# Attention pipeline rescheduled: score halves split across periods, PSUM banks for scores and row maxima reassigned

A Trainium2 kernel in raw Bass, reviewed for correctness before it was run.

## The reference

~~~python
import numpy as np
import jax
import jax.numpy as jnp
def _softmax(x, axis=-1):
    return jax.nn.softmax(x, axis=axis)
def _gelu(x):
    return jax.nn.gelu(x, approximate=True)
def _silu(x):
    return jax.nn.silu(x)
def _sigmoid(x):
    return jax.nn.sigmoid(x)
def _layernorm(x, axis=-1, eps=1e-05):
    m = jnp.mean(x, axis=axis, keepdims=True)
    v = jnp.var(x, axis=axis, keepdims=True)
    return (x - m) / jnp.sqrt(v + eps)
def _scatter_add(tgt, idx, src, axis=0):
    return tgt.at[idx].add(src)
def _segment_sum(src, seg, n):
    return jax.ops.segment_sum(src, seg, n)
kernel_name = 'mk_macaron_d1_jaxref_r8_55cd96'
def setup_inputs(seed: int=0):
    np.random.seed(seed)
    _w = jnp.asarray
    def _L0_attn_setup():
        import jax, jax.numpy as jnp
        import numpy as np
        DIM = 128
        HEADS = 16
        DIM_HEAD = 64
        NUM_FREQS = 16
        INNER = HEADS * DIM_HEAD
        def rotate_half(x):
            x1 = x[..., ::2]
            x2 = x[..., 1::2]
            return jnp.concatenate((-x2, x1), axis=-1)
        def rope_fourier_cache(seq_len, head_dim, num_freqs):
            freqs = 10000.0 ** (-jnp.arange(0, head_dim, 2, dtype=jnp.float32) / head_dim)
            pos = jnp.arange(seq_len, dtype=jnp.float32)[:, None]
            angles = pos * freqs
            sin = jnp.sin(angles)
            cos = jnp.cos(angles)
            sin = jnp.stack([sin, sin], axis=-1).reshape(seq_len, head_dim)
            cos = jnp.stack([cos, cos], axis=-1).reshape(seq_len, head_dim)
            ffreqs = jnp.arange(1, num_freqs + 1, dtype=jnp.float32)
            p = jnp.arange(seq_len, dtype=jnp.float32)[:, None]
            fourier = jnp.concatenate([jnp.sin(p * ffreqs), jnp.cos(p * ffreqs)], axis=-1)
            return (sin, cos, fourier)
        key = jax.random.key(seed)
        ks = jax.random.split(key, 6)
        b, n = (4, 256)
        x = jax.random.normal(ks[0], (b, n, DIM), dtype=jnp.float32)
        w_qkv = jax.random.normal(ks[1], (3 * INNER, DIM), dtype=jnp.float32) * DIM ** (-0.5)
        w_fproj = jax.random.normal(ks[2], (DIM_HEAD, 2 * NUM_FREQS), dtype=jnp.float32) * (2 * NUM_FREQS) ** (-0.5)
        b_fproj = jax.random.normal(ks[3], (DIM_HEAD,), dtype=jnp.float32) * 0.02
        w_out = jax.random.normal(ks[4], (DIM, INNER), dtype=jnp.float32) * INNER ** (-0.5)
        b_out = jax.random.normal(ks[5], (DIM,), dtype=jnp.float32) * 0.02
        return {'x': x, 'w_qkv': w_qkv, 'w_fproj': w_fproj, 'b_fproj': b_fproj, 'w_out': w_out, 'b_out': b_out}
    _L0_attn_in = _L0_attn_setup()
    def _L0_ffn_setup():
        import math
        import jax, jax.numpy as jnp
        import numpy as np
        B, S, H = (4, 256, 128)
        E, K, I = (8, 2, 128)
        NSH = 2
        CF, RSF = (1.25, 1.0)
        key = jax.random.key(seed)
        ks = jax.random.split(key, 8)
        w = lambda k, sh: jax.random.normal(k, sh, dtype=jnp.float32) * 0.02
        return {'hidden_states': jax.random.normal(ks[0], (B, S, H), dtype=jnp.float32), 'gate_w': w(ks[1], (E, H)), 'we_gate': w(ks[2], (E, I, H)), 'we_up': w(ks[3], (E, I, H)), 'we_down': w(ks[4], (E, H, I)), 'ws_gate': w(ks[5], (NSH * I, H)), 'ws_up': w(ks[6], (NSH * I, H)), 'ws_down': w(ks[7], (H, NSH * I))}
    _L0_ffn_in = _L0_ffn_setup()
    _d = {'L0_attn_x': _L0_attn_in['x'], 'L0_attn_w_qkv': _L0_attn_in['w_qkv'], 'L0_attn_w_fproj': _L0_attn_in['w_fproj'], 'L0_attn_b_fproj': _L0_attn_in['b_fproj'], 'L0_attn_w_out': _L0_attn_in['w_out'], 'L0_attn_b_out': _L0_attn_in['b_out'], 'L0_ffn_gate_w': _L0_ffn_in['gate_w'], 'L0_ffn_we_gate': _L0_ffn_in['we_gate'], 'L0_ffn_we_up': _L0_ffn_in['we_up'], 'L0_ffn_we_down': _L0_ffn_in['we_down'], 'L0_ffn_ws_gate': _L0_ffn_in['ws_gate'], 'L0_ffn_ws_up': _L0_ffn_in['ws_up'], 'L0_ffn_ws_down': _L0_ffn_in['ws_down']}
    _x0 = _d['L0_attn_x']
    _d['L0_attn_x'] = jax.random.normal(jax.random.fold_in(jax.random.key(seed), 1), (8, 512, 128), dtype=_x0.dtype)
    del _x0
    return _d
def reference(L0_attn_x, L0_attn_w_qkv, L0_attn_w_fproj, L0_attn_b_fproj, L0_attn_w_out, L0_attn_b_out, L0_ffn_gate_w, L0_ffn_we_gate, L0_ffn_we_up, L0_ffn_we_down, L0_ffn_ws_gate, L0_ffn_ws_up, L0_ffn_ws_down):
    def _L0_attn_ref(x, w_qkv, w_fproj, b_fproj, w_out, b_out):
        import jax, jax.numpy as jnp
        import numpy as np
        DIM = 128
        HEADS = 16
        DIM_HEAD = 64
        NUM_FREQS = 16
        INNER = HEADS * DIM_HEAD
        def rotate_half(x):
            x1 = x[..., ::2]
            x2 = x[..., 1::2]
            return jnp.concatenate((-x2, x1), axis=-1)
        def rope_fourier_cache(seq_len, head_dim, num_freqs):
            freqs = 10000.0 ** (-jnp.arange(0, head_dim, 2, dtype=jnp.float32) / head_dim)
            pos = jnp.arange(seq_len, dtype=jnp.float32)[:, None]
            angles = pos * freqs
            sin = jnp.sin(angles)
            cos = jnp.cos(angles)
            sin = jnp.stack([sin, sin], axis=-1).reshape(seq_len, head_dim)
            cos = jnp.stack([cos, cos], axis=-1).reshape(seq_len, head_dim)
            ffreqs = jnp.arange(1, num_freqs + 1, dtype=jnp.float32)
            p = jnp.arange(seq_len, dtype=jnp.float32)[:, None]
            fourier = jnp.concatenate([jnp.sin(p * ffreqs), jnp.cos(p * ffreqs)], axis=-1)
            return (sin, cos, fourier)
        b, n, _ = x.shape
        scale = DIM_HEAD ** (-0.5)
        qkv = x @ w_qkv.T
        q, k, v = jnp.split(qkv, 3, axis=-1)
        def to_heads(t):
            return t.reshape(b, n, HEADS, DIM_HEAD).transpose(0, 2, 1, 3)
        q, k, v = (to_heads(q), to_heads(k), to_heads(v))
        sin, cos, fourier = rope_fourier_cache(n, DIM_HEAD, NUM_FREQS)
        fenc = fourier @ w_fproj.T + b_fproj
        fenc = fenc[None, None]
        q = q * cos + rotate_half(q) * sin + fenc
        k = k * cos + rotate_half(k) * sin + fenc
        dots = jnp.einsum('bhid,bhjd->bhij', q, k) * scale
        attn = jax.nn.softmax(dots, axis=-1)
        out = jnp.einsum('bhij,bhjd->bhid', attn, v)
        out = out.transpose(0, 2, 1, 3).reshape(b, n, INNER)
        return out @ w_out.T + b_out
    def _L0_ffn_ref(hidden_states, gate_w, we_gate, we_up, we_down, ws_gate, ws_up, ws_down):
        import math
        import jax, jax.numpy as jnp
        import numpy as np
        B, S, H = (4, 256, 128)
        E, K, I = (8, 2, 128)
        NSH = 2
        CF, RSF = (1.25, 1.0)
        orig_shape = hidden_states.shape
        x = hidden_states.reshape(-1, H)
        N = x.shape[0]
        logits = x.astype(jnp.float32) @ gate_w.astype(jnp.float32).T
        scores = jax.nn.softmax(logits, axis=-1)
        topk_w, topk_idx = jax.lax.top_k(scores, K)
        topk_w = topk_w / (topk_w.sum(-1, keepdims=True) + 1e-20) * RSF
        capacity = math.ceil(CF * N * K / E)
        flat = topk_idx.reshape(-1)
        one_hot = jax.nn.one_hot(flat, E, dtype=jnp.int32)
        pos = jnp.cumsum(one_hot, axis=0) - 1
        pos_tok = jnp.take_along_axis(pos, flat[:, None], axis=1)[:, 0]
        keep = (pos_tok < capacity).reshape(N, K)
        topk_w = topk_w * keep.astype(topk_w.dtype)
        comb = jnp.zeros((N, E), jnp.float32).at[jnp.arange(N)[:, None], topk_idx].add(topk_w)
        g = jnp.einsum('nh,eih->nei', x, we_gate)
        u = jnp.einsum('nh,eih->nei', x, we_up)
        eo = jnp.einsum('nei,ehi->neh', jax.nn.silu(g) * u, we_down)
        y = jnp.einsum('neh,ne->nh', eo, comb)
        sh = jax.nn.silu(x @ ws_gate.T) * (x @ ws_up.T) @ ws_down.T
        return (y + sh).reshape(orig_shape)
    x = L0_attn_x
    x = x + 0.5 * _L0_ffn_ref(_layernorm(x, axis=-1), L0_ffn_gate_w, L0_ffn_we_gate, L0_ffn_we_up, L0_ffn_we_down, L0_ffn_ws_gate, L0_ffn_ws_up, L0_ffn_ws_down)
    x = x + _L0_attn_ref(_layernorm(x, axis=-1), L0_attn_w_qkv, L0_attn_w_fproj, L0_attn_b_fproj, L0_attn_w_out, L0_attn_b_out)
    x = x + 0.5 * _L0_ffn_ref(_layernorm(x, axis=-1), L0_ffn_gate_w, L0_ffn_we_gate, L0_ffn_we_up, L0_ffn_we_down, L0_ffn_ws_gate, L0_ffn_ws_up, L0_ffn_ws_down)
    return x
_drawn_inputs = setup_inputs
def setup_inputs(seed=0):
    import zlib
    import numpy as np
    out = dict(_drawn_inputs(seed))
    spreads = {}
    factors = {'L0_attn_b_fproj': 8.0,
     'L0_ffn_gate_w': 8.0,
     'L0_ffn_we_gate': 8.0,
     'L0_ffn_we_up': 8.0,
     'L0_ffn_we_down': 8.0,
     'L0_ffn_ws_gate': 7.103,
     'L0_ffn_ws_up': 7.023,
     'L0_ffn_ws_down': 7.053,
     'L0_attn_b_out': 2.684}
    for name, (base, spread) in spreads.items():
        noise = np.random.default_rng([zlib.crc32(name.encode()), seed]).standard_normal(out[name].shape)
        drawn = base * np.exp(spread * noise) if base else spread * noise
        out[name] = jnp.asarray(drawn.astype(out[name].dtype))
    for name, factor in factors.items():
        out[name] = (out[name] * factor).astype(out[name].dtype)
    return out
~~~

## The kernel before

This version passed the check below.

Parts that the change does not touch are left out, as marked.

~~~python
from contextlib import ExitStack
import concourse.bass as bass
from concourse import mybir
F32 = mybir.dt.float32
F32R = mybir.dt.float32r
BF16 = mybir.dt.bfloat16
I32 = mybir.dt.int32
ALU = mybir.AluOpType
ACT = mybir.ActivationFunctionType
AX = mybir.AxisListType
P = 128
B, T, D = 8, 512, 128
TT = T // P
HEADS, DH = 16, 64
INNER = HEADS * DH
PAIRS = HEADS // 2
NF = 32
E, NSH, TOPK = 8, 2, 2
GROUPS = NSH + E
CAPACITY = -(-5 * B * T * TOPK // (4 * E))
EPS = 1e-5
QSCALE = DH ** -0.5
QK = 2
NH = 4
SETS = 3
RSQRT_MAGIC = 0x5F3759DF
NEWTON = 3
LN_STAGES = 7 + 3 * NEWTON
CB = 2
CT = CB * TT
CHUNKS = B // CB
WINDOW = CB * GROUPS
HALF_E = E // 2
PART = 5
GATE_ROWS = 2 * CB * E
LAG = 3
REST_AT = 1
TOKENS_AT, FRONT_AT = (4, 5), (6, 7)
LOGITS_AT, EXPS_AT, POSITIONS_AT, SHARES_AT = 8, 10, 14, 16
NORM_AT = {1: range(0, 4), 2: range(4, 10), 3: range(10, 16)}
ROUTE_AT = {9: range(0, 4), 10: range(4, 8), 11: range(8, 13), 12: range(13, 19), 13: range(19, 22), 14: range(22, 23), 15: range(23, 24)}
FIRST_ROUTE_AT = {0: range(4, 12), 1: range(12, 19), 2: range(19, 22), 3: range(22, 24)}
JOIN_NORM_AT = {46: (0,), 47: (1, 2), 48: (3, 4, 5), 49: (6, 7), 50: (8, 9), 51: (10, 11), 53: (12, 13), 54: (14, 15)}
JOIN_TOKENS_AT, JOIN_FRONTS_AT, JOIN_LOGITS_AT = 61, 62, 63
FOURIER_AT = 17
# ... lines 46 to 49 left out
UNITS = ffn_units()
FIRST_EXPERT, FIRST_DOWN = CB * NSH, 11
DOWN_AT = [max(i + LAG, FIRST_DOWN + (i - FIRST_EXPERT) // 2 if 0 <= i - FIRST_EXPERT < E else 0)
# ... lines 53 to 64 left out
def macaron(nc, x, w_gate_up, w_down, gate_t, w_qk, w_v, w_out, b_out, fproj, bproj,
            rope, fourier, consts, consts_b, codes, rows, out):
    with ExitStack() as ctx:
        def sb(name, shape, dt=F32):
            return ctx.enter_context(nc.sbuf_tensor(name, shape, dt))
        def sem(name):
            return ctx.enter_context(nc.semaphore(name))
# ... lines 72 to 92 left out
        LATER = (B - 1) * TT
# ... lines 94 to 135 left out
        den_d = nc.dram_tensor("den_d", (B * PAIRS, 4, T // 2), F32).ap()
        rec_d = nc.dram_tensor("rec_d", (B * PAIRS, 2, T), F32).ap()
# ... lines 138 to 143 left out
        share_d = [nc.dram_tensor(f"share_{n}", (CHUNKS, CB, TT, E, P), F32).ap() for n in range(2)]
        bproj_s = sb("bproj_s", [P, 1])
        banks = ctx.enter_context(nc.psum_tensor("banks", [P, 8, T], F32))
# ... lines 147 to 194 left out
        def setup_dve(dve):
            nc.vector.memset(ones_b[:], 1.0).then_inc(consts_ready, 1)
            nc.vector.memset(gate_hl[:].bitcast(F32), 0.0).then_inc(consts_ready, 1)
            nc.vector.memset(neg_max[:], 0.0).then_inc(consts_ready, 1)
            nc.vector.memset(ones_f[:], 1.0).then_inc(consts_ready, 1)
            nc.vector.memset(ones_r[:].bitcast(F32), 1.0).then_inc(consts_ready, 1)
# ... lines 201 to 259 left out
        def ffn(tag, last, share_d, follow=None):
# ... lines 261 to 265 left out
            G, U, Y = (bank[0], bank[1]), (bank[2], bank[3]), (bank[4], bank[5])
            XT, LP = bank[6], bank[7]
# ... lines 268 to 275 left out
            N = len(UNITS)
# ... lines 277 to 317 left out
            def pe(pe, ahead=None):
                def front(b):
                    if last and b == CB:
                        pe.wait_ge(att["den_copied"], att["ys"])
                    if b == 1:
                        pe.wait_ge(s["xn_first"], 1)
                    else:
                        pe.wait_ge(s["xn_ready"], max(b, 1))
                    if b >= CB:
                        pe.wait_ge(s["x_lo_ready"], b)
# ... lines 328 to 383 left out
                def transpose_y(b):
# ... lines 385 to 388 left out
                    if last and b == 0:
                        pe.wait_ge(att["y_done"], att["ys"])
                    if not last and b == 1:
                        pe.wait_ge(fenc_ready, 1)
# ... lines 393 to 454 left out
            def act(act, ahead=None):
# ... lines 456 to 469 left out
                def copy_logits(c):
                    act.wait_ge(s["logits_t"], c + 1)
                    at_least(act, s["logits"], c)
                    nc.scalar.activation(log_t[0:GATE_ROWS], logits_bank(c)[0:GATE_ROWS], ACT.Copy).then_inc(s["logits_copied"], 1)
                def exponentials(c):
                    act.wait_ge(s["shifted"], c + 1)
                    nc.scalar.activation(exps, shifted, ACT.Exp).then_inc(s["exps"], 1)
                def copy_shares(c):
                    act.wait_ge(s["turned"], c + 1)
# ... lines 479 to 535 left out
            def dve(dve, ahead=None):
# ... lines 537 to 539 left out
                per_tile = lambda ap: ap.unsqueeze(1).broadcast_to([P, CT, E])
                def norm(n, c):
                    if n == 0:
                        at_least(dve, s["xn_ready"], CB * c - 1)
# ... lines 544 to 550 left out
                def route(n, c):
# ... lines 552 to 566 left out
                    elif n == 4:
                        dve.wait_ge(s["exps"], c + 1)
                        routed.mark(reduce(first, exps, AX.X, ALU.add))
                    elif n == 5:
# ... lines 571 to 575 left out
                    elif n in (8, 14):
                        routed.mark(tt(equal, probs if n == 8 else others, per_e(best[:, n // 14]), ALU.is_equal))
                    elif n in (9, 15):
                        routed.mark(tt(equal, equal, per_tile(code[:]), ALU.mult))
                    elif n in (10, 16):
                        routed.mark(reduce(top, equal, AX.X, ALU.max))
                    elif n in (11, 17):
                        routed.mark(tt(chosen[:, n // 17], equal, per_e(top), ALU.is_equal))
                    elif n == 12:
                        routed.mark(stt(others, chosen[:, 0], -4.0, probs, ALU.mult, ALU.add))
                    elif n == 18:
                        tt(mask_b[:], chosen[:, 0], chosen[:, 1], ALU.add).then_inc(s["masks"], 1)
                        routed.mark(tt(first, best[:, 0], best[:, 1], ALU.add))
                    elif n == 19:
                        dve.wait_ge(s["masks"], c + 1)
                        routed.mark(tt(others, probs, mask_b[:], ALU.mult))
                        routed.mark(reduce(tile_n[:], mask_b[:].rearrange("p t e -> p e t"), AX.X, ALU.add))
                        routed.mark(ts(rest, first, 1e-20, None, ALU.add))
                    elif n == 20:
# ... lines 595 to 597 left out
                    elif n == 22:
                        dve.wait_ge(s["pos"], c + 1)
                        routed.mark(tt(count[:], count[:], tile_n[:], ALU.add))
                        stt(comb_w[:, now, :], before_it, float(CAPACITY), others, ALU.is_lt, ALU.mult)\
                            .then_inc(s["routed"], 1)
                    else:
                        routed.mark(nc.vector.tensor_copy(count_b[:], count[:]))
                def x_low(b):
# ... lines 606 to 622 left out
                def period(i):
# ... lines 624 to 634 left out
                    if c < CHUNKS:
                        for n in NORM_AT.get(q, ()):
                            norm(n, c)
                        for n in ROUTE_AT.get(q, ()):
                            route(n, c)
# ... lines 640 to 643 left out
                def norm_first(stages):
                    for n in stages:
                        if n == 0:
                            routed.mark(nc.vector.memset(count[:], 0.0))
                            routed.mark(nc.vector.memset(count_b[:], 0.0))
                        norm(n, 0)
                steps.eng = routed.eng = dve
                if ahead in JOIN_NORM_AT:
# ... lines 652 to 723 left out
        def attention():
            s = {n: sem(f"att_{n}") for n in (
                "xn_ready", "xt_ps", "x_hi_ready", "x_lo_ready", "k_ps", "qk_ps", "roped",
                "turned", "with_fourier", "k_sum", "q_sum", "k_high", "q_high", "low", "v_ps", "v_ready",
                "max_ps", "maxes", "shift_ps", "shift_ready", "scores", "probs", "o_ps", "o_copied",
                "den_ps", "den_copied", "den_out", "den_in", "rec_ready", "rec_out", "o_ready",
                "y_ps", "y_done", "bias_added", "early_roped", "norms", "first_applied", "first_sum", "early_norm")}
            rec_in = (sem("att_rec_in0"), sem("att_rec_in1"))
            SA, SB, M2 = (banks[:, i:i + 2, :] for i in (0, 2, 4))
            S = (SA, SB, SB, SA)
            O, W = bank[6], bank[7]
            KQ, MT, XT = SA, SB[:, 0, 0:P], SB[:, 1, :]
            OWN = (slice(0, DH), slice(DH, P))
            Q, K = 0, 1
            N = B * PAIRS
            HALF = T // 2
            W_ALL = 3 + PAIRS + 2
            FILL_FROM = -2 * PAIRS
            EARLY_NORM_AT = {0: range(0, 4), 1: range(4, 7), 2: range(7, 10), 3: range(10, 13), 4: range(13, 16)}
            EARLY_FRONT, EARLY_K, EARLY_Q = 5, 7, 8
            PERIODS = range(-3, N)
            STATS_AT, SMALL_AT = (-2, -1), (0, 1, 2, 3)
# ... lines 746 to 750 left out
            def value_tile(p):
                n = p + 3
                return (n // (2 * TT), n // TT % 2, n % TT) if 0 <= n < B * 2 * TT else None
            def front_at(p):
                return (p + 4) // PAIRS if (p + 4) % PAIRS == 0 and 1 <= (p + 4) // PAIRS < B else None
            def qk_high(act, b):
                act.wait_ge(in_att, 16 * 6)
# ... lines 758 to 791 left out
            def early_dve(dve, k):
# ... lines 793 to 803 left out
                if k == EARLY_FRONT:
                    x_low(dve, 0, W)
                for at, part, done in ((EARLY_K, K, "early_roped"), (EARLY_Q, Q, "roped")):
                    if k == at:
                        dve.wait_ge(s["k_ps" if part == K else "qk_ps"], 1)
                        nc.vector.tensor_tensor(turn[:, 0, part], W, rope_t[:, 0, :], ALU.mult)
                        nc.vector.tensor_tensor(side[:, part], W, rope_t[:, 1, :], ALU.mult).then_inc(s[done], 1)
# ... lines 811 to 823 left out
            def pe(pe, tail=None):
                def values(p):
                    b, half, t = value_tile(p)
                    cols, tok = slice(half * T, (half + 1) * T), slice(t * P, (t + 1) * P)
                    if p == PERIODS[0]:
                        pe.wait_ge(w_lo_ready, W_ALL)
                        pe.wait_ge(s["roped"], 1)
                    pe.wait_ge(s["x_lo_ready"], b + 1)
                    at_least(pe, s["v_ready"], p + 3)
                    at_least(pe, s["den_copied"], p - 1)
                    for n, (a, w) in enumerate(((x2_hi, v_hi), (x2_lo, v_hi), (x2_hi, v_lo))):
                        ins = nc.tensor.matmul(W, a[:, b % 2, tok], w[:, cols], start=(n == 0), stop=(n == 2))
                    ins.then_inc(s["v_ps"], 1)
                def project_both(g, p):
                    pe.wait_ge(s["x_lo_ready"], g // PAIRS + 1)
                    pe.wait_ge(s["roped"], g)
                    at_least(pe, s["probs"], p * TT + 1)
                    project(g, K, KQ[:, K, :])
                    project(g, Q, KQ[:, Q, :]).then_inc(s["qk_ps"], 1)
                def maxima(g, qt):
                    if qt == 0:
                        pe.wait_ge(s["k_high"], g + 1)
                        pe.wait_ge(s["q_high"], g + 1)
                    at_least(pe, s["maxes"], g * TT + qt)
                    for h in range(2):
                        ins = nc.tensor.matmul(M2[:, h, :], qk_h[OWN[h], g % SETS, Q, qt * P:(qt + 1) * P],
                                               qk_h[OWN[h], g % SETS, K, :], start=True, stop=True)
                    ins.then_inc(s["max_ps"], 1)
                def turn_maxima(g, p):
                    pe.wait_ge(s["maxes"], (g + 1) * TT)
                    at_least(pe, s["probs"], p * TT + 2)
                    nc.tensor.transpose(MT, neg_max[:, g % 2, :], ident[:]).then_inc(s["shift_ps"], 1)
                def scores(g, kt):
                    n = g * TT + kt
                    if kt == 0:
                        pe.wait_ge(s["low"], g + 1)
                    if kt == 0:
                        at_least(pe, s["probs"], n)
                    if kt == 2:
                        pe.wait_ge(s["probs"], n)
                        pe.wait_ge(s["shift_ready"], min(g + 2, N))
                        pe.wait_ge(s["x_lo_ready"], min((g + 4) // PAIRS + 1, B))
                    if kt == 3:
                        pe.wait_ge(s["roped"], min(g + 4, N))
                    keys = slice(kt * P, (kt + 1) * P)
                    for i, (k, q) in enumerate(((qk_h, qk_h), (qk_h, qk_l), (qk_l, qk_h))):
                        for h in range(2):
                            nc.tensor.matmul(S[kt][:, h, :], k[OWN[h], g % SETS, K, keys],
                                             q[OWN[h], g % SETS, Q, :], start=(i == 0), stop=False)
                    if kt == 0:
                        pe.wait_ge(s["shift_ready"], g + 1)
                    for h in range(2):
                        ins = nc.tensor.matmul(S[kt][:, h, :], ones_r[OWN[h], :], shift[OWN[h], g % 2, :],
                                               start=False, stop=True)
                    ins.then_inc(s["scores"], 1)
                def apply_v(g, kt):
                    if kt == 0:
                        pe.wait_ge(s["probs"], (g + 1) * TT)
                        pe.wait_ge(s["v_ready"], min(g + TT, B * 2 * TT))
                        at_least(pe, s["o_copied"], g)
                        at_least(pe, s["y_done"], g - 2)
                    for h in range(2):
                        n = 2 * (g % PAIRS) + h
                        ins = nc.tensor.matmul(O[OWN[h], :], v_all[:, kt, n * DH:(n + 1) * DH],
                                               pt[:, g % 2, kt, h * T:(h + 1) * T], start=(kt == 0), stop=(kt == TT - 1))
                    if kt == 1:
                        ins.then_inc(s["first_applied"], 1)
                    if kt == TT - 1:
                        ins.then_inc(s["o_ps"], 1)
                def denominators(g, p):
                    pe.wait_ge(s["v_ready"], min(p + 4, B * 2 * TT))
                    at_least(pe, s["den_copied"], g)
                    pe.wait_ge(s["first_sum"], g + 1)
                    for n, kt in enumerate((2, 3, 0)):
                        for h in range(2):
                            for a in range(2):
                                c, first = 32 * (2 * h + a), h * T + a * HALF
                                ins = nc.tensor.matmul(W[c:c + 32, 0:HALF], ones_f[:],
                                                       pt[:, g % 2, kt, first:first + HALF], start=(n == 0), stop=(n == 2))
                    ins.then_inc(s["den_ps"], 1)
                def project_out(g, p):
                    pe.wait_ge(s["o_ready"], g + 1)
                    pe.wait_ge(s["o_copied"], min(p, N))
                    at_least(pe, s["y_done"], g)
                    for t in range(TT):
                        ins = nc.tensor.matmul(O[:, t * P:(t + 1) * P], o_t[:, g % 2, t * P:(t + 1) * P],
                                               wo[:, g % PAIRS, :], start=True, stop=True)
                    ins.then_inc(s["y_ps"], 1)
                def period(p):
                    new, ahead, nxt, last = p + 3, p + 2, p + 1, p - 1
                    if exists(nxt):
                        maxima(nxt, 2)
                    if exists(p):
                        scores(p, 0)
                        scores(p, 1)
                    if exists(nxt):
                        maxima(nxt, 3)
                    if p == JOIN_LOGITS_AT:
                        ffn2["tensor"](pe, "logits")
                    if exists(last):
                        for kt in range(TT):
                            apply_v(last, kt)
                    if p == JOIN_LOGITS_AT:
                        ffn2["tensor"](pe, "turn")
                    if exists(nxt):
                        turn_maxima(nxt, p)
                    if p == JOIN_FRONTS_AT:
                        ffn2["tensor"](pe, "fronts")
                    if front_at(p) is not None:
                        pe.wait_ge(s["xn_ready"], front_at(p))
                        at_least(pe, s["probs"], p * TT + 2)
                        front(front_at(p), XT)
                    if exists(new) and new > 0:
                        project_both(new, p)
                    if value_tile(p):
                        values(p)
                    if exists(p - 3):
                        project_out(p - 3, p)
                    if exists(ahead):
                        maxima(ahead, 0)
                    if exists(p):
                        scores(p, 2)
                        scores(p, 3)
                    if exists(ahead):
                        maxima(ahead, 1)
                    if exists(last):
                        denominators(last, p)
                if tail is None:
                    pe.wait_ge(ffn1["x_done"], B)
                    for p in PERIODS:
                        period(p)
                    for kt in range(TT):
                        apply_v(N - 1, kt)
                elif tail == 0:
                    project_out(N - 3, N)
                    denominators(N - 1, N)
                elif tail == 5:
                    project_out(N - 2, N)
                elif tail == 10:
                    project_out(N - 1, N)
            def act(act, tail=None):
# ... lines 965 to 967 left out
                def values(p):
                    b, half, t = value_tile(p)
                    act.wait_ge(s["v_ps"], p + 4)
                    at_least(act, s["o_ps"], (b - 1) * PAIRS + (half + 1) * TT)
                    nc.scalar.activation(v_all[:, t, half * T:(half + 1) * T], W, ACT.Copy).then_inc(s["v_ready"], 1)
                def exponentials(g, kt):
                    act.wait_ge(s["scores"], g * TT + kt + 1)
                    if kt == 0:
                        at_least(act, s["den_ps"], g - 1)
                    nc.scalar.activation(pt[:, g % 2, kt, :], S[kt].rearrange("p h q -> p (h q)"),
                                         ACT.Exp, scale=QSCALE).then_inc(s["probs"], 1)
                def high(g, part, summed, done):
                    act.wait_ge(summed, g + 1)
                    nc.scalar.activation(qk_h[:, g % SETS, part], turn[:, g % 2, part], ACT.Copy).then_inc(done, 1)
                def normalise_tokens(b):
                    act.wait_ge(s["norms"], 1)
# ... lines 984 to 989 left out
                def copy_o(g):
                    act.wait_ge(s["o_ps"], g + 1)
                    at_least(act, s["o_ready"], g - 1)
                    nc.scalar.activation(o_raw[:, g % 2], O, ACT.Copy).then_inc(s["o_copied"], 1)
                def copy_den(g):
                    act.wait_ge(s["den_ps"], g + 1)
                    at_least(act, s["den_out"], 16 * g)
                    nc.scalar.activation(den_rows[:, 0:HALF], W[:, 0:HALF], ACT.Copy).then_inc(s["den_copied"], 1)
                def period(p):
                    ahead, last = p + 2, p - 1
                    if exists(p):
                        exponentials(p, 0)
                        exponentials(p, 1)
                    if exists(ahead):
                        high(ahead, K, s["k_sum"], s["k_high"])
                        high(ahead, Q, s["q_sum"], s["q_high"])
                    if p == JOIN_LOGITS_AT:
                        ffn2["scalar"](act, "logits")
                    if exists(last):
                        copy_o(last)
                    if p == JOIN_TOKENS_AT:
                        ffn2["scalar"](act, "tokens")
                    if p == JOIN_FRONTS_AT:
                        ffn2["scalar"](act, "high")
                    if front_at(p) is not None:
                        x_high(front_at(p))
                    if value_tile(p):
                        values(p)
                    if exists(p):
                        exponentials(p, 2)
                        exponentials(p, 3)
                    if front_at(p + 1) is not None:
                        normalise_tokens(front_at(p + 1))
                    if exists(last):
                        copy_den(last)
                    if p == JOIN_LOGITS_AT:
                        ffn2["scalar"](act, "exps")
                if tail is None:
                    for p in PERIODS:
                        period(p)
                    copy_o(N - 1)
                elif tail == 0:
                    copy_den(N - 1)
            def dve(dve, tail=None):
                def rope(g):
                    dve.wait_ge(s["qk_ps"], g + 1)
                    at_least(dve, s["low"], g - 1)
                    dve.wait_ge(s["turned"], 64 * g)
                    for to, part in ((turn[:, g % 2], 0), (side[:], 1)):
                        ins = nc.vector.tensor_tensor(to, KQ, rope_t[:, part:part + 1, :].broadcast_to([P, QK, T]), ALU.mult)
                    ins.then_inc(s["roped"], 1)
                def maxima(g, qt):
                    dve.wait_ge(s["max_ps"], g * TT + qt + 1)
                    if qt == 0:
                        at_least(dve, s["shift_ps"], g - 1)
                    nc.vector.tensor_reduce(neg_max[:, g % 2, qt::DH], M2, AX.X, ALU.max,
                                            negate=True).then_inc(s["maxes"], 1)
                def spread_maxima(g):
                    dve.wait_ge(s["shift_ps"], g + 1)
                    at_least(dve, s["scores"], (g - 1) * TT)
                    nc.vector.tensor_tensor(shift[:, g % 2, :].rearrange("p (t q) -> p t q", t=TT),
                                            MT.unsqueeze(1).broadcast_to([P, TT, P]),
                                            own_rows[:].unsqueeze(2).broadcast_to([P, TT, P]),
                                            ALU.mult).then_inc(s["shift_ready"], 1)
                def reciprocals(g):
                    dve.wait_ge(s["den_in"], 16 * (g + 1))
                    at_least(dve, s["rec_out"], 16 * (g - 1))
                    nc.vector.reciprocal(rec_c[:, g % 2], den_c[:]).then_inc(s["rec_ready"], 1)
                def residual(g):
                    dve.wait_ge(s["y_ps"], g + 1)
                    dve.wait_ge(s["bias_added"], g // PAIRS + 1)
                    xb = x_tok[:, g // PAIRS].rearrange("p t d -> p (t d)")
                    nc.vector.tensor_tensor(xb, O, xb, ALU.add).then_inc(s["y_done"], 1)
                    dve.wait_ge(s["y_done"], g + 1)
                steps = Steps(dve, dve_step["att"])
                later = lambda t: x_tok[:, 1 + t // TT, t % TT, :]
# ... lines 1066 to 1069 left out
                def small_steps(p, i):
                    n = len(SMALL_AT) * SMALL_AT.index(p) + i
                    if n < LN_STAGES - 2:
                        norm_small(steps, n + 1, LATER)
                    elif n == LN_STAGES - 2:
                        steps.wait()
                        nc.vector.scalar_tensor_tensor(shift_all[:], mean_all[:], -1.0, rs_all[:], ALU.mult,
                                                       ALU.mult).then_inc(s["norms"], 1)
                def norm(p, i):
                    if p in SMALL_AT:
                        small_steps(p, i)
                def period(p):
                    new, ahead, nxt, last = p + 3, p + 2, p + 1, p - 1
                    if exists(nxt):
                        maxima(nxt, 2)
                    norm(p, 0)
                    if exists(nxt):
                        maxima(nxt, 3)
                    if p in STATS_AT:
                        statistics(p)
                    norm(p, 1)
                    if exists(p - 2):
                        reciprocals(p - 2)
                    norm(p, 2)
                    if p in JOIN_NORM_AT:
                        ffn2["vector"](dve, p)
                    if exists(nxt):
                        spread_maxima(nxt)
                    if p == JOIN_TOKENS_AT:
                        ffn2["vector"](dve, "tokens")
                    if p == JOIN_FRONTS_AT:
                        ffn2["vector"](dve, "low")
                    if front_at(p) is not None:
                        x_low(dve, front_at(p), XT)
                    if exists(new) and new > 0:
                        rope(new)
                    norm(p, 3)
                    if exists(ahead):
                        maxima(ahead, 0)
                        maxima(ahead, 1)
                    if exists(p - 3):
                        residual(p - 3)
                    if p == JOIN_LOGITS_AT:
                        ffn2["vector"](dve, "route")
                assert LN_STAGES == len(SMALL_AT) * 4
                if tail is None:
                    dve.wait_ge(ffn1["x_done"], B)
                    for p in PERIODS:
                        period(p)
# ... lines 1119 to 1127 left out
            def pool(pool):
                def fourier_part(g, part, roped, n):
                    pool.wait_ge(roped, g + 1)
                    nc.gpsimd.tensor_tensor(turn[:, g % 2, part], turn[:, g % 2, part], fenc[:],
                                            ALU.add).then_inc(s["with_fourier"], 1)
# ... lines 1133 to 1137 left out
                def low(g, part, high):
                    pool.wait_ge(high, g + 1)
                    return nc.gpsimd.tensor_tensor(qk_l[:, g % SETS, part], turn[:, g % 2, part], qk_h[:, g % SETS, part],
                                                   ALU.subtract)
                def first_sum(g):
                    pool.wait_ge(s["first_applied"], g + 1)
                    nc.gpsimd.tensor_tensor(pt[:, g % 2, 0, :], pt[:, g % 2, 0, :], pt[:, g % 2, 1, :],
                                            ALU.add).then_inc(s["first_sum"], 1)
                def normalise(g):
                    pool.wait_ge(rec_in[g % 2], 32 * (g // 2 + 1))
                    pool.wait_ge(s["o_copied"], g + 1)
# ... lines 1149 to 1151 left out
                def bias(b):
                    if b:
                        pool.wait_ge(s["xn_ready"], b)
                    nc.gpsimd.tensor_tensor(x_tok[:, b], x_tok[:, b], bo[:].unsqueeze(1).broadcast_to([P, TT, D]),
                                            ALU.add).then_inc(s["bias_added"], 1)
                def period(p):
                    new, ahead = p + 3, p + 2
                    if exists(p) and p % PAIRS == 1:
                        bias(p // PAIRS)
                    if exists(ahead):
                        turned_part(ahead, K, s["k_sum"], 1)
                        turned_part(ahead, Q, s["q_sum"], 2)
                    if exists(p - 3):
                        normalise(p - 3)
                    if exists(ahead):
                        low(ahead, K, s["k_high"])
                        low(ahead, Q, s["q_high"]).then_inc(s["low"], 1)
                    if exists(p - 1):
                        first_sum(p - 1)
                    if exists(new):
                        fourier_part(new, K, s["roped"], 1)
                        fourier_part(new, Q, s["roped"], 2)
                pool.wait_ge(fenc_ready, 1)
                pool.wait_ge(ffn1["x_done"], B)
                for p in PERIODS:
                    period(p)
                normalise(N - 3)
                first_sum(N - 1)
                normalise(N - 2)
                normalise(N - 1)
            def sync(sp, tail=False):
                half = DH // 2
                def turn_partitions(g):
                    sp.wait_ge(s["roped"], g + 1)
                    at_least(sp, s["q_sum"], g)
                    for h in range(2):
                        for a in range(2):
                            first = h * DH + a * half
                            sp.dma_start(side_turned[first:first + half],
                                         side[h * DH + 1 - a:(h + 1) * DH:2]).then_inc(s["turned"], 16)
                def reciprocals_out(g):
                    sp.wait_ge(s["rec_ready"], g + 1)
                    sp.dma_start(rec_d[g].rearrange("h (a p c) -> p h a c", a=2, p=P), rec_c[:, g % 2]).then_inc(s["rec_out"], 16)
                def reciprocals_in(g):
                    sp.wait_ge(s["rec_out"], 16 * (g + 1))
                    at_least(sp, s["o_ready"], g - 1)
                    for h in range(2):
                        sp.dma_start(rec_all[h * DH:(h + 1) * DH, g % 2],
                                     rec_d[g, h:h + 1].broadcast_to([DH, T])).then_inc(rec_in[g % 2], 16)
                def den_in(g):
                    sp.wait_ge(s["den_copied"], g + 1)
                    at_least(sp, s["rec_ready"], g)
                    sp.dma_start(den_d[g], den_rows[0:P:32, 0:HALF]).then_inc(s["den_out"], 16)
                    sp.wait_ge(s["den_out"], 16 * (g + 1))
                    sp.dma_start(den_c[:].rearrange("p h a c -> p (h a) c"),
                                 den_d[g].rearrange("r (p c) -> p r c", p=P)).then_inc(s["den_in"], 16)
                if tail:
                    reciprocals_out(N - 1)
                    reciprocals_in(N - 1)
                    return
                for p in PERIODS:
                    if exists(p - 2):
                        reciprocals_out(p - 2)
                        reciprocals_in(p - 2)
                    if exists(p + 3):
                        turn_partitions(p + 3)
                    if exists(p - 1):
                        den_in(p - 1)
                reciprocals_out(N - 2)
                reciprocals_in(N - 2)
                den_in(N - 1)
            return dict(tensor=pe, scalar=act, vector=dve, gpsimd=pool, sync=sync, y_done=s["y_done"], ys=N,
                        xt_ps=s["xt_ps"], den_ps=s["den_ps"], den_copied=s["den_copied"],
                        early=dict(tensor=early_pe, scalar=early_act, vector=early_dve))
        att = attention()
        ffn1 = ffn("f1", False, share_d[0], follow=att["early"])
        ffn2 = ffn("f2", True, share_d[1])
        @block.sync
        def _(sp):
            setup_sync(sp)
            ffn1["sync"](sp)
            att["sync"](sp)
            ffn2["sync"](sp)
        @block.scalar
        def _(act):
            setup_act(act)
            ffn1["scalar"](act)
            att["scalar"](act)
            ffn2["scalar"](act)
        @block.vector
        def _(dve):
            setup_dve(dve)
            ffn1["vector"](dve)
            att["vector"](dve)
            ffn2["vector"](dve)
        @block.tensor
        def _(pe):
            ffn1["tensor"](pe)
            att["tensor"](pe)
            ffn2["tensor"](pe)
        @block.gpsimd
        def _(pool):
            ffn1["gpsimd"](pool)
            att["gpsimd"](pool)
            ffn2["gpsimd"](pool)
def kernel(L0_attn_x, L0_attn_w_qkv, L0_attn_w_fproj, L0_attn_b_fproj, L0_attn_w_out, L0_attn_b_out,
           L0_ffn_gate_w, L0_ffn_we_gate, L0_ffn_we_up, L0_ffn_we_down, L0_ffn_ws_gate, L0_ffn_ws_up,
# ... lines 1259 to 1263 left out
    a = np.asarray
    wqkv = a(L0_attn_w_qkv).reshape(3, HEADS, DH, D)
    half = DH // 2
    turned = np.r_[2 * np.arange(half) + 1, 2 * np.arange(half)]
    qk = wqkv[0:QK].reshape(QK, PAIRS, P, D).transpose(3, 1, 0, 2)
# ... lines 1269 to 1272 left out
    fproj = a(L0_attn_w_fproj).T
    freqs = np.float32(10000.0) ** (-np.arange(0, DH, 2, dtype=np.float32) / np.float32(DH))
    pos = np.arange(T, dtype=np.float32)
    angles = (pos[:, None] * freqs[None, :]).astype(np.float32).astype(np.float64)
    cos = np.repeat(np.cos(angles), 2, axis=1).T
    sin = np.repeat(np.sin(angles), 2, axis=1).T * np.where(np.arange(DH) < half, -1.0, 1.0)[:, None]
    sin[turned] = sin.copy()
    rope = np.stack([cos, sin]).astype(np.float32)
# ... lines 1281 to 1286 left out
    codes = np.broadcast_to((E - np.arange(E))[None, :], (P, E)).astype(np.float32)
    rows = (np.arange(P)[:, None] % DH == np.arange(TT)[None, :]).astype(np.float32)
    bf = ml_dtypes.bfloat16
    arrays = {
# ... lines 1291 to 1309 left out
    for name, v in arrays.items():
        v = np.ascontiguousarray(v)
        inputs[f"in_{name}"] = v
        args.append(nc.dram_tensor(f"in_{name}", v.shape, mybir.dt.from_np(v.dtype), kind="ExternalInput").ap())
    out = nc.dram_tensor("out", (B, T, D), F32, kind="ExternalOutput").ap()
# ... lines 1315 to 1318 left out
~~~

## The change

The change shortens the critical path of the attention loop. The last two score tiles of a pair move into the next period, and all four row-maximum tiles of a pair are computed in one period. Scores now alternate between the `SB` and `SA` bank pairs. One of the four maximum tiles goes to the idle O and W banks so that TensorE need not wait for VectorE on every tile. Waits, the denominator copies and the Pool and Sync orders are retimed to match.

~~~diff
--- before.py
+++ after.py
@@ -729,10 +729,11 @@
                 "den_ps", "den_copied", "den_out", "den_in", "rec_ready", "rec_out", "o_ready",
                 "y_ps", "y_done", "bias_added", "early_roped", "norms", "first_applied", "first_sum", "early_norm")}
             rec_in = (sem("att_rec_in0"), sem("att_rec_in1"))
             SA, SB, M2 = (banks[:, i:i + 2, :] for i in (0, 2, 4))
-            S = (SA, SB, SB, SA)
-            O, W = bank[6], bank[7]
+            S = (SB, SA, SB, SA)
+            O, W, OW = bank[6], bank[7], banks[:, 6:8, :]
+            M = (M2, M2, OW, M2)
             KQ, MT, XT = SA, SB[:, 0, 0:P], SB[:, 1, :]
             OWN = (slice(0, DH), slice(DH, P))
             Q, K = 0, 1
             N = B * PAIRS
@@ -836,35 +837,45 @@
                     ins.then_inc(s["v_ps"], 1)
                 def project_both(g, p):
                     pe.wait_ge(s["x_lo_ready"], g // PAIRS + 1)
                     pe.wait_ge(s["roped"], g)
-                    at_least(pe, s["probs"], p * TT + 1)
+                    at_least(pe, s["probs"], p * TT + 2)
                     project(g, K, KQ[:, K, :])
                     project(g, Q, KQ[:, Q, :]).then_inc(s["qk_ps"], 1)
                 def maxima(g, qt):
                     if qt == 0:
                         pe.wait_ge(s["k_high"], g + 1)
                         pe.wait_ge(s["q_high"], g + 1)
-                    at_least(pe, s["maxes"], g * TT + qt)
+                    if qt == 2:
+                        pe.wait_ge(s["v_ready"], min(g + 2, B * 2 * TT))
+                        at_least(pe, s["den_copied"], g - 2)
+                        at_least(pe, s["y_done"], g - 4)
+                    else:
+                        at_least(pe, s["maxes"], g * TT + max(qt - 1, 0))
                     for h in range(2):
-                        ins = nc.tensor.matmul(M2[:, h, :], qk_h[OWN[h], g % SETS, Q, qt * P:(qt + 1) * P],
+                        ins = nc.tensor.matmul(M[qt][:, h, :], qk_h[OWN[h], g % SETS, Q, qt * P:(qt + 1) * P],
                                                qk_h[OWN[h], g % SETS, K, :], start=True, stop=True)
                     ins.then_inc(s["max_ps"], 1)
                 def turn_maxima(g, p):
                     pe.wait_ge(s["maxes"], (g + 1) * TT)
-                    at_least(pe, s["probs"], p * TT + 2)
+                    at_least(pe, s["probs"], p * TT + 1)
                     nc.tensor.transpose(MT, neg_max[:, g % 2, :], ident[:]).then_inc(s["shift_ps"], 1)
                 def scores(g, kt):
                     n = g * TT + kt
                     if kt == 0:
                         pe.wait_ge(s["low"], g + 1)
-                    if kt == 0:
-                        at_least(pe, s["probs"], n)
+                        at_least(pe, s["probs"], n - 1)
+                    if kt == 0 and g == 0:
+                        pe.wait_ge(s["shift_ready"], 1)
+                    if kt == 1:
+                        at_least(pe, s["probs"], n - 1)
+                        pe.wait_ge(s["roped"], min(g + 3, N))
                     if kt == 2:
-                        pe.wait_ge(s["probs"], n)
+                        pe.wait_ge(s["probs"], n - 1)
                         pe.wait_ge(s["shift_ready"], min(g + 2, N))
                         pe.wait_ge(s["x_lo_ready"], min((g + 4) // PAIRS + 1, B))
                     if kt == 3:
+                        pe.wait_ge(s["probs"], n - 1)
                         pe.wait_ge(s["roped"], min(g + 4, N))
                     keys = slice(kt * P, (kt + 1) * P)
                     for i, (k, q) in enumerate(((qk_h, qk_h), (qk_h, qk_l), (qk_l, qk_h))):
                         for h in range(2):
@@ -879,8 +890,9 @@
                 def apply_v(g, kt):
                     if kt == 0:
                         pe.wait_ge(s["probs"], (g + 1) * TT)
                         pe.wait_ge(s["v_ready"], min(g + TT, B * 2 * TT))
+                        pe.wait_ge(s["maxes"], min((g + 3) * TT - 1, N * TT))
                         at_least(pe, s["o_copied"], g)
                         at_least(pe, s["y_done"], g - 2)
                     for h in range(2):
                         n = 2 * (g % PAIRS) + h
@@ -909,10 +921,16 @@
                         ins = nc.tensor.matmul(O[:, t * P:(t + 1) * P], o_t[:, g % 2, t * P:(t + 1) * P],
                                                wo[:, g % PAIRS, :], start=True, stop=True)
                     ins.then_inc(s["y_ps"], 1)
                 def period(p):
-                    new, ahead, nxt, last = p + 3, p + 2, p + 1, p - 1
+                    new, nxt, last = p + 3, p + 1, p - 1
                     if exists(nxt):
+                        maxima(nxt, 0)
+                    if exists(last):
+                        scores(last, 2)
+                        scores(last, 3)
+                    if exists(nxt):
+                        maxima(nxt, 1)
                         maxima(nxt, 2)
                     if exists(p):
                         scores(p, 0)
                         scores(p, 1)
@@ -930,29 +948,24 @@
                     if p == JOIN_FRONTS_AT:
                         ffn2["tensor"](pe, "fronts")
                     if front_at(p) is not None:
                         pe.wait_ge(s["xn_ready"], front_at(p))
-                        at_least(pe, s["probs"], p * TT + 2)
+                        at_least(pe, s["probs"], p * TT + 1)
                         front(front_at(p), XT)
                     if exists(new) and new > 0:
                         project_both(new, p)
                     if value_tile(p):
                         values(p)
                     if exists(p - 3):
                         project_out(p - 3, p)
-                    if exists(ahead):
-                        maxima(ahead, 0)
-                    if exists(p):
-                        scores(p, 2)
-                        scores(p, 3)
-                    if exists(ahead):
-                        maxima(ahead, 1)
                     if exists(last):
                         denominators(last, p)
                 if tail is None:
                     pe.wait_ge(ffn1["x_done"], B)
                     for p in PERIODS:
                         period(p)
+                    scores(N - 1, 2)
+                    scores(N - 1, 3)
                     for kt in range(TT):
                         apply_v(N - 1, kt)
                 elif tail == 0:
                     project_out(N - 3, N)
@@ -996,8 +1009,13 @@
                     at_least(act, s["den_out"], 16 * g)
                     nc.scalar.activation(den_rows[:, 0:HALF], W[:, 0:HALF], ACT.Copy).then_inc(s["den_copied"], 1)
                 def period(p):
                     ahead, last = p + 2, p - 1
+                    if exists(p - 2):
+                        copy_den(p - 2)
+                    if exists(last):
+                        exponentials(last, 2)
+                        exponentials(last, 3)
                     if exists(p):
                         exponentials(p, 0)
                         exponentials(p, 1)
                     if exists(ahead):
@@ -1014,20 +1032,17 @@
                     if front_at(p) is not None:
                         x_high(front_at(p))
                     if value_tile(p):
                         values(p)
-                    if exists(p):
-                        exponentials(p, 2)
-                        exponentials(p, 3)
                     if front_at(p + 1) is not None:
                         normalise_tokens(front_at(p + 1))
-                    if exists(last):
-                        copy_den(last)
-                    if p == JOIN_LOGITS_AT:
-                        ffn2["scalar"](act, "exps")
                 if tail is None:
                     for p in PERIODS:
                         period(p)
+                    copy_den(N - 2)
+                    exponentials(N - 1, 2)
+                    exponentials(N - 1, 3)
+                    ffn2["scalar"](act, "exps")
                     copy_o(N - 1)
                 elif tail == 0:
                     copy_den(N - 1)
             def dve(dve, tail=None):
@@ -1041,9 +1056,9 @@
                 def maxima(g, qt):
                     dve.wait_ge(s["max_ps"], g * TT + qt + 1)
                     if qt == 0:
                         at_least(dve, s["shift_ps"], g - 1)
-                    nc.vector.tensor_reduce(neg_max[:, g % 2, qt::DH], M2, AX.X, ALU.max,
+                    nc.vector.tensor_reduce(neg_max[:, g % 2, qt::DH], M[qt], AX.X, ALU.max,
                                             negate=True).then_inc(s["maxes"], 1)
                 def spread_maxima(g):
                     dve.wait_ge(s["shift_ps"], g + 1)
                     at_least(dve, s["scores"], (g - 1) * TT)
@@ -1078,20 +1093,18 @@
                 def norm(p, i):
                     if p in SMALL_AT:
                         small_steps(p, i)
                 def period(p):
-                    new, ahead, nxt, last = p + 3, p + 2, p + 1, p - 1
+                    new, nxt = p + 3, p + 1
                     if exists(nxt):
-                        maxima(nxt, 2)
-                    norm(p, 0)
-                    if exists(nxt):
-                        maxima(nxt, 3)
+                        for qt in range(TT):
+                            maxima(nxt, qt)
                     if p in STATS_AT:
                         statistics(p)
-                    norm(p, 1)
                     if exists(p - 2):
                         reciprocals(p - 2)
-                    norm(p, 2)
+                    for i in range(3):
+                        norm(p, i)
                     if p in JOIN_NORM_AT:
                         ffn2["vector"](dve, p)
                     if exists(nxt):
                         spread_maxima(nxt)
@@ -1103,11 +1116,8 @@
                         x_low(dve, front_at(p), XT)
                     if exists(new) and new > 0:
                         rope(new)
                     norm(p, 3)
-                    if exists(ahead):
-                        maxima(ahead, 0)
-                        maxima(ahead, 1)
                     if exists(p - 3):
                         residual(p - 3)
                     if p == JOIN_LOGITS_AT:
                         ffn2["vector"](dve, "route")
@@ -1157,18 +1167,18 @@
                 def period(p):
                     new, ahead = p + 3, p + 2
                     if exists(p) and p % PAIRS == 1:
                         bias(p // PAIRS)
+                    if exists(p - 3):
+                        normalise(p - 3)
                     if exists(ahead):
                         turned_part(ahead, K, s["k_sum"], 1)
                         turned_part(ahead, Q, s["q_sum"], 2)
-                    if exists(p - 3):
-                        normalise(p - 3)
+                    if exists(p - 1):
+                        first_sum(p - 1)
                     if exists(ahead):
                         low(ahead, K, s["k_high"])
                         low(ahead, Q, s["q_high"]).then_inc(s["low"], 1)
-                    if exists(p - 1):
-                        first_sum(p - 1)
                     if exists(new):
                         fourier_part(new, K, s["roped"], 1)
                         fourier_part(new, Q, s["roped"], 2)
                 pool.wait_ge(fenc_ready, 1)
@@ -1210,14 +1220,14 @@
                     reciprocals_in(N - 1)
                     return
                 for p in PERIODS:
                     if exists(p - 2):
+                        den_in(p - 2)
                         reciprocals_out(p - 2)
                         reciprocals_in(p - 2)
                     if exists(p + 3):
                         turn_partitions(p + 3)
-                    if exists(p - 1):
-                        den_in(p - 1)
+                den_in(N - 2)
                 reciprocals_out(N - 2)
                 reciprocals_in(N - 2)
                 den_in(N - 1)
             return dict(tensor=pe, scalar=act, vector=dve, gpsimd=pool, sync=sync, y_done=s["y_done"], ys=N,
~~~

## The check

The check is the build for the chip, then a run in the instruction-level simulator with its race detector on. The run must end, and the outputs must be finite and agree with the reference within bounds. The ways it can end:

A. it passes
B. a data race: two accesses to the same memory (SBUF, PSUM or DRAM) that nothing orders, a PSUM bank conflict among them
C. a semaphore race: a wait that different increments can meet, or an increment or clear that is not ordered with a wait and can change what the wait sees
D. deadlock or hang: instructions wait on each other for ever, whether the build finds the cycle, the simulator stops, or the run times out
E. NaN or inf turns up in an output or on the way
F. wrong values: finite, but they differ from the reference by more than the check allows
G. a read of memory that was never written or still holds another tile's data, or an access out of bounds
H. the build refuses the kernel: no space, an operand or instruction that the hardware rules do not allow, or a check of the builder such as low-precision accumulation
I. the chip stops the program with an error

## The review, before the run

**Row maxima in M2 (banks 4 and 5): least trusted.** `M = (M2, M2, OW, M2)`, so tiles 0, 1 and 3 of a pair share the same two banks. TensorE writes them, and VectorE reads them in `tensor_reduce(neg_max[...], M[qt], ...)` and increments `maxes`. The old guard was `g * TT + qt`. The new one is `at_least(pe, s["maxes"], g * TT + max(qt - 1, 0))`.
- qt=0 needs tile 3 of pair g-1 read, which is `4g`. The code waits for `4g`. Safe.
- qt=3 needs tile 1 read, which is `4g+2`. The code waits for `4g+2`. Safe.
- qt=1 needs tile 0 read, which is `4g+1`. The code waits for `4g + max(0,0) = 4g`, one too few.

Another wait between the two could close the gap. Between `maxima(nxt, 0)` and `maxima(nxt, 1)` TensorE issues only `scores(last, 2)` and `scores(last, 3)`, with these waits:
- `probs` comes from ScalarE and concerns pair p-1.
- `shift_ready >= p+1` is met by `spread_maxima(p)` in VectorE's period p-1.
- `roped >= p+3` is met by `rope(p+2)`, also in period p-1.
- `x_lo_ready` is earlier still.

All of these precede VectorE's `maxima(nxt, 0)`, so none proves that read finished. At p=-1 there is no `last` and the argument is 0, so no wait stands there at all. Tile 1's matmuls can follow tile 0's at once, into banks that VectorE has only just been allowed to read. This is an unordered write after read, and a TensorE/VectorE access to one bank and quadrant, which the Trainium skill's PSUM page calls a collision.

**O and W (banks 6 and 7), now also holding tile 2.** Before the write:
- `v_ready >= g+2` covers `values(g-2)`.
- `den_copied >= g-2` covers `copy_den(g-3)`.
- `y_done >= g-4` covers `residual(g-5)`.
- `copy_o(g-3)` is covered by the previous period's `project_out` wait. For g=3 and 4 it precedes `values(g-2)` on ScalarE.

After the write, `apply_v` waits for `(g+3)*TT-1`, which includes tile 2 of `nxt`. In periods -1 and 0, `turn_maxima` waits for all four tiles before `values` writes W. Safe.

**Scores in SB and SA.**
- `scores(p,0)` waits for `4p-1`, so the preceding SB tile has been read.
- `scores(p,1)` waits for `4p`, the preceding SA tile.
- Tiles 2 and 3 wait for `4p+1` and `4p+2`.
- MT and XT share SB and are covered by `shift_ready` and `x_lo_ready`. The first pair has an explicit `shift_ready >= 1`.
- KQ shares SA and is covered by `probs >= 4p+2` before projection and by `roped` before tile 3. Safe.

**SBUF reuse.**
- `qk_h` has three sets. `high(p+2)` reuses set p-1, but ScalarE first runs `exponentials(p-1,3)`, which waits for those last scores. `low` follows `k_high` and `q_high`.
- `shift[g % 2]` is guarded by `scores >= (g-1)*TT`, and `pt` by `den_ps >= g-1`. Safe.

**Progress.**
- `copy_den(p-2)` opens ScalarE's period p, after TensorE finished `denominators(p-2)` in p-1.
- Sync's `den_in(p-2)` precedes `reciprocals_out(p-2)`, as VectorE's `reciprocals(p-2)` requires.
- Pool's `first_sum(p-1)` needs only `first_applied`.
- At p=63, VectorE's route may wait for `exps`, now issued after `exponentials(63,3)`. TensorE reaches those scores without needing the route, as far as the visible code shows.
- Each `maxes`, `probs`, `max_ps` and `den_copied` count has one incrementing engine, so no semaphore race appears.

**Numerics, shapes and build.** `OW` has the shape of `M2`. The matmul flags and sizes are unchanged, and each half still fills one bank. If the race were not reported, overwritten maxima could give a wrong softmax shift, but the detector should speak first.

Some ffn2 join code is not visible. Its bank use at periods 62 and 63 adds slight doubt, of the same kind.

Chances: A 4%, B 88%, C 2%, D 3%, E 0.5%, F 1.5%, G 0.5%, H 0.3%, I 0.2%.

Forecast: B.

## The result

The version failed with a data race.

~~~text
PsumBankConflict: PSUM bank conflict (core 0): DVE READ(banks) and the earlier PE WRITE(banks) both use PSUM bank 4, partitions 0-31, and nothing orders them: the earlier instruction is PE instruction #722 and engine DVE is only synchronized with PE instructions through #721. Two engines may not access one 2048-byte PSUM bank within the same 32-partition quadrant at the same time, reads included and whether or not their bytes overlap (here partitions 0-127 on PE and 0-127 on DVE): the bank is one single-ported RAM per partition and the hardware does not arbitrate. On trn2 the NEFF runs to completion and NRT reports TRAINIUM_NC_ERROR_TYPE_PSUM_COLLISION (NRT_EXEC_COMPLETED_WITH_ERR, code 1004), a colliding read can return corrupted data and a colliding Activation or DVE write is mostly dropped; measured for every pairing of a PE write, an Activation read or write and a DVE read or write in one block, clean across quadrants and across banks. Order the two with a semaphore wait, or put them on different banks. (neuron-cc's scheduler fences such pairs, in a pass concourse does not run; Tile serializes the accesses to each PSUM bank.)
Prior Instruction I-7781 :  PE Matmult out=[dt.float32@banks_set+2048:[[4096, 128], [1, 512]]] in=[dt.float32r@qk_h_set+512:[[3072, 64], [1, 512]], dt.float32r@qk_h_set+128:[[3072, 64], [1, 128]]] start_tensor_calc=True stop_tensor_calc=True tile_size=(64, 128) tile_position=(0, 0) 
Current Instruction I-4305 : DVE TensorReduce wait:S[att_max_ps]>=1 out=[dt.float32@neg_max_set:[[256, 128], [64, 2]]] in=[dt.float32@banks_set+2048:[[4096, 128], [512, 2], [1, 512]]] op=AluOpType.max axis=AxisListType.X negate=True  update:S[att_maxes]++1
~~~

## The repair

A later version passed the same check. Against the failing version:

~~~diff
--- before.py
+++ after.py
@@ -844,19 +844,19 @@
                 def maxima(g, qt):
                     if qt == 0:
                         pe.wait_ge(s["k_high"], g + 1)
                         pe.wait_ge(s["q_high"], g + 1)
                     if qt == 2:
                         pe.wait_ge(s["v_ready"], min(g + 2, B * 2 * TT))
                         at_least(pe, s["den_copied"], g - 2)
                         at_least(pe, s["y_done"], g - 4)
                     else:
-                        at_least(pe, s["maxes"], g * TT + max(qt - 1, 0))
+                        at_least(pe, s["maxes"], g * TT + (qt if qt < 2 else 2))
                     for h in range(2):
                         ins = nc.tensor.matmul(M[qt][:, h, :], qk_h[OWN[h], g % SETS, Q, qt * P:(qt + 1) * P],
                                                qk_h[OWN[h], g % SETS, K, :], start=True, stop=True)
                     ins.then_inc(s["max_ps"], 1)
                 def turn_maxima(g, p):
                     pe.wait_ge(s["maxes"], (g + 1) * TT)
                     at_least(pe, s["probs"], p * TT + 1)
                     nc.tensor.transpose(MT, neg_max[:, g % 2, :], ident[:]).then_inc(s["shift_ps"], 1)
                 def scores(g, kt):
~~~

## Why

**The fault.** `M = (M2, M2, OW, M2)` puts row-maximum tiles 0, 1 and 3 of a pair in the same two banks, `banks[:, 4:6, :]`. TensorE may overwrite one of these tiles only after VectorE has reduced the previous one, which VectorE signals on `maxes`. The failing wait is `at_least(pe, s["maxes"], g * TT + max(qt - 1, 0))`.

With `TT = 4`, it asks for the following:
- qt=0: `4g`, so tile 3 of the previous pair has been read. Correct.
- qt=1: `4g`, the same value. Tile 0 of this pair counts as read only at `4g + 1`, so the wait is one short.
- qt=3: `4g + 2`, so tile 1 has been read. Correct.

The `- 1` suits qt=3, because tile 2 between them lives in `OW`. Tile 1 has no tile elsewhere between it and tile 0.

**How the message arises.** The reading instruction waits for `S[att_max_ps]>=1` and writes `neg_max_set` at offset 0. In `maxima`, `g * TT + qt + 1 = 1` gives g=0, qt=0. The matmul reads its 128-column operand at `qk_h_set+128`, which is `qt * P` for qt=1 in set 0. It covers the first 64 partitions and writes `banks_set+2048`, which is 4 × 512 and so bank 4. It is therefore the h=0 matmul of tile 1 of pair 0.

Both come from the period p=-1, where `nxt` is 0. There is no `last` then, so no `scores` call separates `maxima(nxt, 0)` from `maxima(nxt, 1)`. The `maxes` threshold is 0 and holds nothing back.

Tile 0's last matmul raises `max_ps`, which synchronizes VectorE with TensorE through #721. Tile 1's first matmul is the earlier #722. Nothing makes it wait for the reduction, so both use bank 4 unordered.

**Later pairs.** By the code, the gap recurs whenever qt=1. The waits in `scores(last, 2)` and `scores(last, 3)` concern `probs`, `shift_ready`, `x_lo_ready` and `roped` values. None of them depends on VectorE's read of the new pair's tile 0. The run reports only pair 0.

**The repair.** One line changes: `g * TT + (qt if qt < 2 else 2)`. It gives `4g`, `4g + 1` and `4g + 2` for qt = 0, 1 and 3. Only qt=1 differs from the failing version. TensorE now writes tile 1 only after VectorE's increment for tile 0, so the overwrite and the bank overlap are both removed. This is a cure, not a way around the checker.

It adds no cycle: `maxima(g, 0)` on VectorE needs tile 0's `max_ps` and an earlier `shift_ps`, and the repaired version passed. No other line of the rescheduling had to change.

**Not settled.** The report does not say whether tile 0's scores were actually overwritten before they were reduced, nor what the output would have been.

## On a chip

Yes, it can do harm: the Trainium skill's PSUM page reports that a TensorE write and a VectorE read overlapping in one bank and quadrant end with status 1004 and mostly give the reader wrong data, and by the code tile 1 may also overwrite tile 0 before its maximum is taken. Whether the two accesses would overlap in time in this kernel on a chip was not run.

## The review in hindsight

The review was right, both in the letter and in the place. The deciding step was to evaluate the new threshold for each tile instead of accepting its shape: "The code waits for `4g + max(0,0) = 4g`, one too few."

It then asked whether another wait between the two calls could supply the missing order, and listed those in `scores(last, 2)` and `scores(last, 3)`. It also singled out p=-1, where "there is no `last` and the argument is 0", and the tool's pair comes from exactly that period.

It named both effects, the overwrite and the bank collision, and the tool reported the second. Its closing of the other bank moves, such as `OW` and the SB/SA alternation, agrees with the repaired version passing with only this threshold changed. No real flaw shows.

## What to carry to other kernels

When a rotation over PSUM banks is changed so that some steps use other banks, recompute each step's wait from the last step that used the same bank, and tabulate the threshold for every step, the first ones included. A single formula with a clamp can be right for most steps and one short for another. Then check the first trip separately, because calls that sit between two steps in later trips may be absent there. A semaphore by which the reader follows the writer does not stop the writer's next write; that needs an order from the reader back to the writer, such as a wait on the reader's count.
